# A change to a kernel

A Trainium2 kernel in Tile. Each change is traced through the code before it is run; then its result is given, and at the end why.

## The inputs

The reference program's inputs, by name, type and shape:

~~~text
x: float32 [16, 128, 512]
ctx_512: float32 [16, 128, 128]
L0_ffn_gate_weight: float32 [32, 512]
L0_ffn_e_bias: float32 [32]
L0_ffn_w1: float32 [32, 256, 512]
L0_ffn_w2: float32 [32, 512, 256]
L0_ffn_w3: float32 [32, 256, 512]
L0_ffn_shared_w1: float32 [256, 512]
L0_ffn_shared_w2: float32 [512, 256]
L0_ffn_shared_w3: float32 [256, 512]
~~~

## The kernel

This version passes the check below. Parts that the changes do not touch are left out, as marked.

~~~python
from contextlib import ExitStack, nullcontext
import concourse.bass as bass
import concourse.tile as tile
from concourse import mybir
from concourse.bass import ts
from concourse.masks import make_identity
from concourse._compat import with_exitstack
F32 = mybir.dt.float32
F16 = mybir.dt.float16
I32 = mybir.dt.int32
AF = mybir.ActivationFunctionType
ALU = mybir.AluOpType
AX = mybir.AxisListType
PSUM = bass.MemoryType.PSUM
DRAM = bass.MemoryType.DRAM
P = 128
EPS = 1e-5
HD = 16
G = 4
NG = 8
TOPK_GROUP = 4
SCALING = 2.5
LOWEST = -3.4e38
TOPK = 8
NW = 3
ROOM = [704, 660, 640, 628, 616, 608, 604, 600, 596, 584, 580, 560, 544, 540, 540, 536]
ROOM += [528, 520, 512, 512, 508, 500, 496, 492, 488, 480, 480, 472, 464, 460, 448, 440]
CAPS = (
    [704, 672] + [640] * 3 + [608] * 6 + [576] + [544] * 6 + [512] * 7 + [480] * 5 + [448] * 2
)
ORDER = [18, 0, 11, 1, 29, 2, 3, 4]
ORDER += [r for k in range(6) for r in (5 + k, 12 + k)]
ORDER += [*range(19, 29), 30, 31]
BIG = 32768
WARM = 18
FILL = {-1: 4, 0: 3}
# ... lines 37 to 52 left out
):
    nc = tc.nc
    B, S, D = x.shape
    E, _, ND, I = w1.shape
    NI = I // P
    KV = D // HD // G
    NT = B
    NTB = NT // 4
    TB = 512
    GE = E // NG
    begins = [sum(CAPS[r] for r in ORDER[:k]) for k in range(E + 1)]
    begin_of = {r: begins[k] for k, r in enumerate(ORDER)}
    NS = begins[E] // P
    const = ctx.enter_context(tc.tile_pool(name="const", bufs=1))
    xpool = ctx.enter_context(tc.tile_pool(name="xp", bufs=1))
    xnp = ctx.enter_context(tc.tile_pool(name="xnp", bufs=3))
    dram = ctx.enter_context(tc.tile_pool(name="dram", bufs=1, space=DRAM))
    ident = const.tile([P, P], F32, name="ident")
    xs = [xpool.tile([P, D], F32, tag=f"x{b}", name=f"x{b}") for b in range(B)]
    xnT = [
        xpool.tile([P, ND, TB], F32, tag=f"xnT{k}", name=f"xnT{k}") for k in range(NTB)
    ]
    def layernorm_stats(b, mv):
        st = xnp.tile([P, 6], F32, tag="st", name="st")
        nc.vector.bn_stats(st, xs[b])
        nc.vector.bn_aggr(mv[:, b, :], st)
    def layernorm_rstd(mv, rstd, eng):
        n = mv.shape[1]
        ve = xnp.tile([P, B], F32, tag="ve", name="ve")[:, 0:n]
        eng.tensor_scalar(ve, mv[:, :, 1], EPS, None, ALU.add)
        r = xnp.tile([P, B], I32, tag="r", name="r")[:, 0:n]
        eng.tensor_scalar(
            r, ve.bitcast(I32), -0.5, float(0x5F3759DF), ALU.mult, ALU.add
        )
        r = r.bitcast(F32)
        h = xnp.tile([P, B], F32, tag="h", name="h")[:, 0:n]
        for i in range(3):
            to = rstd if i == 2 else r
            if eng is nc.vector:
                eng.scalar_tensor_tensor(h, r, -0.5, r, ALU.mult, ALU.mult)
                eng.tensor_tensor(h, h, ve, ALU.mult)
                eng.scalar_tensor_tensor(to, h, 1.5, r, ALU.add, ALU.mult)
            else:
                eng.tensor_tensor(h, r, r, ALU.mult)
                eng.tensor_tensor(h, h, ve, ALU.mult)
                eng.tensor_scalar(h, h, -0.5, 1.5, ALU.mult, ALU.add)
                eng.tensor_tensor(to, h, r, ALU.mult)
    def normalized_T(b, mv, rstd, dst, ps_tr):
        xn = xnp.tile([P, D], F32, tag="xn", name="xn")
        nc.vector.tensor_scalar(
            xn, xs[b], mv[:, b, 0:1], rstd[:, b : b + 1], ALU.subtract, ALU.mult
        )
        tr = ps_tr.tile([P, ND, P], F32, tag="tr", name="tr")
        for k in range(ND):
            nc.tensor.transpose(tr[:, k, :], xn[:, ts(k, P)], ident)
        nc.scalar.copy(dst, tr)
        return xn
    rc = ctx.enter_context(tc.tile_pool(name="rc", bufs=1))
    fp = ctx.enter_context(tc.tile_pool(name="fp", bufs=2))
    sap = ctx.enter_context(tc.tile_pool(name="sap", bufs=1))
    mv1 = const.tile([P, B, 2], F32, name="mv1")
    rstd1 = const.tile([P, B], F32, name="rstd1")
    mv2 = const.tile([P, B, 2], F32, name="mv2")
    rstd2 = const.tile([P, B], F32, name="rstd2")
    logits = const.tile([P, NT, E], F32, name="logits")
    gw = const.tile([P, ND, E], F32, name="gw")
    eb = const.tile([P, E], F32, name="eb")
    sup = const.tile([P, 2, ND, I], F32, name="sup")
    sdn = const.tile([P, NI, D], F32, name="sdn")
    rows = dram.tile([NT * P, D + E], F32, name="rows")
    not_small = const.tile([1, 1], I32, name="not_small")
    token = const.tile([P, NS], I32, name="token")
    owner = const.tile([P, E], F32, name="owner")
    owner2 = const.tile([P, E - 1], F32, name="owner2")
    order = const.tile([1, E], I32, name="order")
    limit = const.tile([P, E], F32, name="limit")
    more = const.tile([1, 1], I32, name="more")
    def first_rstd(first, n, eng=nc.vector):
        bs = slice(first, first + n)
        layernorm_rstd(mv1[:, bs, :], rstd1[:, bs], eng)
    def iota(shape, pattern, mult, dtype, name, base=0):
        i = ints.tile(shape, I32, tag="i", name="i")
        nc.gpsimd.iota(i, pattern, base=base, channel_multiplier=mult)
        f = rc.tile(shape, dtype, name=name)
        nc.gpsimd.tensor_copy(f, i)
        return f
    def fixed(shape, dtype, name, value):
        t = rc.tile(shape, dtype, name=name)
        nc.gpsimd.memset(t, value)
        return t
    SYNC = mybir.DependencyInfo(mybir.DependencyClass.Sync, mybir.DependencyReason.DATA)
    ORDERED = {
# ... lines 145 to 151 left out
    table = const.tile([P, 1], F32, name="table")
    nc.vector.memset(table, 0.0)
    wz = const.tile([P, P], F32, name="wz")
    nc.vector.memset(wz, 0.0)
    make_identity(nc, ident)
    ints = ctx.enter_context(tc.tile_pool(name="ints", bufs=2))
# ... lines 158 to 165 left out
    before = fixed([P, P], F16, "before", 0.0)
# ... lines 167 to 175 left out
    def second_rstd(first, n, eng=nc.vector):
        bs = slice(first, first + n)
        layernorm_rstd(mv2[:, bs, :], rstd2[:, bs], eng)
    xn2 = {}
    def gate_rows(b, eng):
        xn = xnp.tile([P, D], F32, tag="xn", name="xn")
        eng.tensor_scalar(
            xn, xs[b], mv2[:, b, 0:1], rstd2[:, b : b + 1], ALU.subtract, ALU.mult
        )
        nc.sync.dma_start(rows[ts(b, P), 0:D], xn)
        xn2[b] = xn
    def gate_turn(b, tr, copy=nc.scalar.copy):
        xn = xn2.pop(b)
        for k in range(ND):
            nc.tensor.transpose(tr[:, k, :], xn[:, ts(k, P)], ident)
        copy(xnT[b // 4][:, :, ts(b % 4, P)], tr)
    def gate_logits(b, ps_lg):
        cols = ts(b % 4, P)
        lg = ps_lg.tile([P, 2 * P], F32, tag="lg", name="lg")[:, 0:E]
        for k in range(ND):
            nc.tensor.matmul(
                lg,
                lhsT=xnT[b // 4][:, k, cols],
                rhs=gw[:, k, :],
                start=(k == 0),
                stop=(k == ND - 1),
            )
        nc.vector.tensor_copy(logits[:, b, :], lg)
    acts = [sap.tile([P, NI, TB], F32, name=f"sa{k}") for k in range(NTB)]
    def shared_up(k, i, bank, later, products):
        g, u = bank(), bank()
        sl = fp.tile([P, TB], F32, tag="ssl", name="ssl")
        for w, acc in ((0, g), (1, u)):
            for d in range(ND):
# ... lines 210 to 216 left out
                if d == ND - 1 and w == 0:
                    later.append(lambda: nc.scalar.activation(sl, g, AF.Silu))
                if d == ND - 1 and w == 1:
                    products.append(
# ... lines 221 to 223 left out
    HP = 2 * HD
    NJ = KV // 2
    quarter = [slice(4 * k, 4 * k + 4) for k in range(NTB)]
    def attention_small():
        with ExitStack() as ph:
            kpool = ph.enter_context(tc.tile_pool(name="kp", bufs=1))
            ap2 = ph.enter_context(tc.tile_pool(name="ap2", bufs=2))
            pp = ph.enter_context(tc.tile_pool(name="pp", bufs=5))
            ps_sc = ph.enter_context(tc.tile_pool(name="ps_sc", bufs=2, space=PSUM))
            ps_x = ph.enter_context(tc.tile_pool(name="ps_x", bufs=1, space=PSUM))
            ps_lg = ph.enter_context(tc.tile_pool(name="ps_lg", bufs=1, space=PSUM))
            ps_oT = ph.enter_context(tc.tile_pool(name="ps_oT", bufs=1, space=PSUM))
            qTs, ps, oTs, xqs = {}, {}, {}, {}
            cn = kpool.tile([P, B, KV * HD], F32, name="cn")
            cTs = kpool.tile([P, B, P], F32, name="cTs")
            def load_keys(k, eng):
                eng.dma_start(
                    cTs[:, quarter[k], :], cT[quarter[k]].rearrange("b e t -> e b t")
                )
            def load_values(k, eng):
                eng.dma_start(
                    cn[:, quarter[k], :], c[quarter[k]].rearrange("b t e -> t b e")
                )
            for half, eng in enumerate((nc.sync, nc.scalar)):
                rows_of_half = slice(half * P // 2, (half + 1) * P // 2)
                eng.dma_start(xs[0][rows_of_half], x[0][rows_of_half])
            nc.sync.dma_start(xs[1], x[1])
            load_keys(0, nc.sync)
            for b in range(2, 4):
                nc.sync.dma_start(xs[b], x[b])
            load_values(0, nc.sync)
            for k in range(1, NTB):
                load_keys(k, nc.sync)
                load_values(k, nc.sync)
                for b in range(4 * k, 4 * k + 4):
                    nc.sync.dma_start(xs[b], x[b])
                if k == 1:
                    nc.sync.dma_start(gw, gwT)
# ... lines 262 to 265 left out
            warm = ps_lg.tile([P, 2 * P], F32, tag="lg", name="warm")[:, 0:P]
            def keep_warm(n):
                for _ in range(n):
                    nc.tensor.matmul(warm, lhsT=wz, rhs=wz, start=True, stop=True)
            keep_warm(WARM)
            nc.scalar.activation(table, table, AF.Exp)
            odd = kpool.tile([P, 2], F32, name="odd")
            for i in range(2):
                nc.vector.tensor_reduce(
                    odd[:, i : i + 1],
                    ident.rearrange("p (j i d) -> p i j d", i=2, d=HD)[:, i],
                    AX.XY,
                    ALU.add,
                )
            kzs = [kpool.tile([P, 4, 2, P], F32, name=f"kz{k}") for k in range(2)]
            vas = [kpool.tile([P, 4, KV, HP], F32, name=f"va{k}") for k in range(2)]
            def keys(k):
                for i in range(2):
                    to, of = kzs[k % 2][:, :, i, :], cTs[:, quarter[k], :]
                    if k == 0:
                        nc.scalar.activation(to, of, AF.Copy, scale=odd[:, i : i + 1])
                    else:
                        nc.gpsimd.tensor_scalar(to, of, odd[:, i : i + 1], None, ALU.mult)
            def fixed_values(k, eng):
                eng.memset(vas[k], 0.0)
                eng.memset(vas[k][:, :, :, HD : HD + 1], 1.0)
            def values_of(k):
                (nc.gpsimd.tensor_copy if k else nc.scalar.copy)(
                    vas[k % 2][:, :, :, 0:HD].rearrange("p b k d -> p (b k) d"),
                    cn[:, quarter[k], :].rearrange("p b (k d) -> p (b k) d", d=HD),
                )
            kn = kpool.tile([P, NTB, 4 * KV], F32, name="kn")
            def key_lengths(k):
                sq = kpool.tile([P, 4 * KV, HD], F32, tag="sq", name="sq")
                nc.scalar.activation(
                    sq.rearrange("p k d -> p (k d)"),
                    cn[:, quarter[k], :].rearrange("p b e -> p (b e)"),
                    AF.Square,
                )
                nc.vector.tensor_reduce(kn[:, k, :], sq, AX.X, ALU.add)
            km = kpool.tile([P, 1], F32, name="km")
            kTs = []
            def longest():
                nc.vector.tensor_reduce(km, kn, AX.XY, ALU.max)
            def longest_turned():
                kTs.append(ps_lg.tile([P, 2 * P], F32, tag="lg", name="kT")[0:1, 0:P])
                nc.tensor.transpose(kTs[0], km, ident)
            def compare_lengths():
                kmax = kpool.tile([1, 1], F32, name="kmax")
                nc.vector.tensor_reduce(kmax, kTs[0], AX.X, ALU.max)
                nc.vector.tensor_scalar(
                    not_small, kmax, 75.0**2 * HD / D, None, ALU.is_ge
                )
            def rows_of(b):
                xqs[b] = ap2.tile([P, G, KV, HD], F32, tag="xq", name="xq")
                nc.vector.tensor_scalar(
                    xqs[b].rearrange("p g k d -> p k g d"),
                    xs[b].rearrange("p (k g d) -> p k g d", g=G, d=HD),
                    mv1[:, b, 0:1],
                    rstd1[:, b : b + 1],
                    ALU.subtract,
                    ALU.mult,
                )
            fixed_values(0, nc.vector)
            layernorm_stats(0, mv1)
            first_rstd(0, 1)
            rows_of(0)
            layernorm_stats(1, mv1)
            keys(0)
            values_of(0)
            H = P // 2
            halves = [slice(h * H, (h + 1) * H) for h in range(2)]
            def transposes(*sets):
                x = ps_x.tile([P, 2, 2, 2, P], F32, tag="x", name="x")
                for s, (of, split, _) in enumerate(sets):
                    for k in range(4):
                        for h, rows in enumerate(halves):
                            if split:
                                to = x[:, h, :, s, ts(k, P // 4)]
                                by = ident[rows, rows].rearrange("p (a b) -> p a b", a=2)
                            else:
                                to = x[:, h, k // 2, s, ts(k % 2, H)]
                                by = ident[rows, rows]
                            nc.tensor.matmul(
                                to,
                                lhsT=of[rows, k, :],
                                rhs=by,
                                start=True,
                                stop=True,
                                is_transpose=True,
                                tile_position=(h * H, 0),
                            )
                for s, (_, _, then) in enumerate(sets):
                    then(x[:, :, :, s])
            def queries(b):
                xn = xqs.pop(b).rearrange("p g k d -> p g (k d)")
                def then(x):
                    qTs[b] = ap2.tile([P, 2, 2, P], F32, tag="qT", name="qT")
                    nc.vector.tensor_copy(qTs[b], x)
                return xn, False, then
            def scores(b, i):
                scs = [ps_sc.tile([P, 2, TB], F32, tag="sc", name="sc") for _ in range(NJ // 2)]
                qT = qTs[b].rearrange("p h r s -> p (h r s)")
                for j in range(NJ):
                    rows = slice(j * HP, (j + 1) * HP)
                    nc.tensor.matmul(
                        scs[j // 2][:, j % 2],
                        lhsT=kzs[b // 4 % 2][rows, b % 4, i, :],
                        rhs=qT[rows],
                        start=True,
                        stop=True,
                        tile_position=(j * HP, 0),
                    )
                for j, sc in enumerate(scs):
                    p = pp.tile([P, 2, TB], F32, tag="p", name="p")
                    nc.scalar.activation(p, sc, AF.Exp, scale=1.0 / HD**0.5)
                    ps[b, i, 2 * j], ps[b, i, 2 * j + 1] = p[:, 0], p[:, 1]
            def values(b, i):
                oT = ps_oT.tile([P, TB], F32, tag="oT", name="oT")
# ... lines 385 to 393 left out
                t = ap2.tile([P, G, P], F32, tag="oTs", name="oTs")
# ... lines 395 to 399 left out
            def add(b, i, o):
                ri = ap2.tile([P, NJ, G], F32, tag="ri", name="ri")
                nc.vector.reciprocal(ri, o[:, :, :, HD])
                at = ap2.tile([P, NJ, G, HD], F32, tag="at", name="at")
                nc.vector.tensor_tensor(
                    at,
                    o[:, :, :, 0:HD],
                    ri.unsqueeze(3).to_broadcast([P, NJ, G, HD]),
                    ALU.mult,
                )
                part = xs[b].rearrange("p (j i g d) -> p i j g d", i=2, g=G, d=HD)[:, i]
                nc.gpsimd.tensor_tensor(part, part, at, ALU.add)
            def added(b, i):
                return (
                    oTs.pop((b, i)),
                    True,
                    lambda x: add(b, i, x.rearrange("p h r (g e) -> p (h r) g e", e=HP)),
                )
            def turn_of(b):
                def then(x):
                    nc.scalar.copy(
                        xnT[b // 4][:, :, ts(b % 4, P)].rearrange(
                            "p (r k) (h s) -> p h r k s", r=2, h=2
                        ),
                        x.rearrange("p h r (k s) -> p h r k s", k=2),
                    )
                return xn2.pop(b).rearrange("p (k d) -> p k d", d=P), False, then
            parts_of = {}
            fold = kpool.tile([P, E], F32, name="fold")
            def fold_of():
                nc.vector.tensor_reduce(
                    fold, ident.rearrange("p (k e) -> p e k", e=E), AX.X, ALU.add
                )
            def gate_parts(b):
                lgT = ps_lg.tile([P, 2 * P], F32, tag="lg", name="lgT")
                for k in range(ND):
                    nc.tensor.matmul(
                        lgT[k * E : (k + 1) * E],
                        lhsT=gw[:, k, :],
                        rhs=xnT[b // 4][:, k, ts(b % 4 // 2, 2 * P)],
                        start=True,
                        stop=True,
                        tile_position=(0, k * E),
                    )
                parts_of[b] = ap2.tile([P, 2 * P], F32, tag="lgTs", name="lgTs")
                nc.scalar.copy(parts_of[b], lgT)
            def gate_sums(b):
                t = parts_of.pop(b)
                lg = ps_lg.tile([P, 2 * P], F32, tag="lg", name="lg2")[:, 0 : 2 * E]
                for i in range(2):
                    nc.tensor.matmul(
                        lg[:, ts(i, E)], lhsT=t[:, ts(i, P)], rhs=fold, start=True, stop=True
                    )
                nc.vector.tensor_copy(
                    logits[:, b : b + 2, :], lg.rearrange("p (b e) -> p b e", e=E)
                )
            items = [(b, i) for b in range(B) for i in range(2)]
            N = len(items)
            head, tail = {}, {}
            def at_head(n, f, *a):
                head.setdefault(n, []).append((f, a))
            def at_tail(n, f, *a):
                tail.setdefault(n, []).append((f, a))
            for b in (2, 3):
                at_head(0, layernorm_stats, b, mv1)
            at_tail(0, first_rstd, 1, 3)
            at_tail(0, rows_of, 1)
            at_tail(1, rows_of, 2)
            for b, n in ((4, 1), (5, 1), (6, 2), (7, 2)):
                at_tail(n, layernorm_stats, b, mv1)
            at_head(3, first_rstd, 4, 4, nc.gpsimd)
            for k in range(2, NTB):
                for m in range(4):
                    at_head(8 * k - 10 + m // 2, layernorm_stats, 4 * k + m, mv1)
                at_head(8 * k - 8, first_rstd, 4 * k, 4, nc.gpsimd)
            for b in range(3, B):
                at_head(2 * b - 3, rows_of, b)
            at_head(3, fixed_values, 1, nc.gpsimd)
            at_head(4, keys, 1)
            at_head(5, values_of, 1)
            for k in range(2, NTB):
                at_head(8 * k - 7, keys, k)
                at_head(8 * k - 6, values_of, k)
            for k in range(NTB):
                at_head(17 + k, key_lengths, k)
            at_head(21, longest)
            at_tail(21, longest_turned)
            at_tail(22, compare_lengths)
            turned, parts, sums = {}, {}, {}
            at_head(4, fold_of)
            for first in range(0, 12, 3):
                for b in range(first, first + 3):
                    at_tail(2 * b + 4, layernorm_stats, b, mv2)
                at_head(2 * first + 9, second_rstd, first, 3, nc.gpsimd)
            for b in range(11):
                n = min(2 * b + 13, b + 21)
                turned[n] = b
                at_head(max(n - 3, b + 19 if b > 8 else 0), gate_rows, b, nc.gpsimd)
            at_head(30, gate_rows, 11, nc.gpsimd)
# ... lines 499 to 501 left out
            at_tail(28, layernorm_stats, 12, mv2)
            at_head(30, layernorm_stats, 13, mv2)
            at_head(30, second_rstd, 12, 2, nc.gpsimd)
            at_tail(31, gate_rows, 12, nc.vector)
            transposes(queries(0))
            keep_warm(FILL[-1])
            for n in range(N):
                for f, a in head.get(n, ()):
                    f(*a)
                scores(*items[n])
                if n == 1:
                    transposes(queries(1))
                if n > 0:
                    values(*items[n - 1])
                if n in parts:
                    gate_parts(parts[n])
                sets = []
                if n % 2 == 0 and 0 < n // 2 < B - 1:
                    sets.append(queries(n // 2 + 1))
                if n > 1:
                    sets.append(added(*items[n - 2]))
                if n in turned:
                    sets.append(turn_of(turned[n]))
                if sets:
                    transposes(*sets)
                keep_warm(FILL.get(n, 0))
                if n in sums:
# ... lines 529 to 531 left out
            gu = ps_sc.tile([P, 2, TB], F32, tag="sc", name="gu")
# ... lines 533 to 535 left out
            def filler(n):
                for _ in range(n):
                    next(matmuls)
            transposes(added(*items[N - 2]), turn_of(11))
            values(*items[N - 1])
            gate_sums(8)
            gate_rows(13, nc.vector)
            both = ps_x.tile([P, 2, ND, P], F32, tag="x", name="tr")
            tr, o = both[:, 0], both[:, 1]
            gate_turn(12, tr)
            last = oTs.pop(items[N - 1])
            for g in range(G):
                nc.tensor.transpose(o[:, g], last[:, g, :], ident)
            add(*items[N - 1], o.rearrange("p g (j e) -> p j g e", e=HP))
            gate_turn(13, tr)
            layernorm_stats(14, mv2)
# ... lines 552 to 555 left out
            layernorm_stats(15, mv2)
            second_rstd(14, 2)
            filler(1)
            gate_parts(12)
            filler(2)
            gate_rows(15, nc.vector)
            gate_rows(14, nc.vector)
            gate_sums(12)
            gate_turn(15, tr)
            gate_turn(14, o, nc.vector.tensor_copy)
            filler(1)
            gate_parts(14)
# ... lines 568 to 570 left out
    def attention_general():
        for b in range(B):
            nc.sync.dma_start(xs[b], x[b])
        with ExitStack() as ph:
            ps_tr = ph.enter_context(tc.tile_pool(name="ps_tr", bufs=1, space=PSUM))
            kpool = ph.enter_context(tc.tile_pool(name="kp", bufs=1))
            ap2 = ph.enter_context(tc.tile_pool(name="ap2", bufs=2))
            ap3 = ph.enter_context(tc.tile_pool(name="ap3", bufs=3))
            ps_sc = ph.enter_context(tc.tile_pool(name="ps_sc", bufs=3, space=PSUM))
            ps_pT = ph.enter_context(tc.tile_pool(name="ps_pT", bufs=2, space=PSUM))
            ps_o = ph.enter_context(tc.tile_pool(name="ps_o", bufs=2, space=PSUM))
            NKB = 2
            kbds = []
            for i in range(NKB):
                kb = kpool.tile([P, ND, 2 * G, P], F32, tag=f"kbd{i}", name=f"kbd{i}")
                (nc.gpsimd if i else nc.vector).memset(kb, 0.0)
                kbds.append(kb)
            def load_bd(b):
                src = cT[b].rearrange("(n k d) t -> d k n t", n=ND, k=2)
                for j in range(2 * G):
                    nc.sync.dma_start(
                        kbds[b % NKB][j * HD : (j + 1) * HD, :, j, :], src[:, j // G]
                    )
            load_bd(0)
            for b in range(B):
                layernorm_stats(b, mv1)
            first_rstd(0, B)
            qTs, vas, scs, pTs, os = {}, {}, {}, {}, {}
            def prepare(b):
                if b > 0:
                    load_bd(b)
                cv = ap3.tile([P, KV * HD], F32, tag="cv", name="cv")
                nc.sync.dma_start(cv, c[b])
                va = ap3.tile([P, KV, HD + 1], F32, tag="va", name="va")
                nc.gpsimd.memset(va[:, :, HD : HD + 1], 1.0)
                nc.gpsimd.tensor_copy(
                    va[:, :, 0:HD], cv.rearrange("p (k d) -> p k d", d=HD)
                )
                qT = ap2.tile([P, ND, P], F32, tag="qT", name="qT")
                normalized_T(b, mv1, rstd1, qT, ps_tr)
                qTs[b], vas[b] = qT, va
            def scores(b, k):
                sc = ps_sc.tile([P, G, P], F32, tag="sc", name="sc")
                nc.tensor.matmul(
                    sc,
                    lhsT=qTs[b][:, k // 2, :],
                    rhs=kbds[b % NKB][:, k // 2, (k % 2) * G : (k % 2 + 1) * G, :],
                    start=True,
                    stop=True,
                )
                mx = ap3.tile([P, G], F32, tag="mx", name="mx")
                nc.vector.tensor_reduce(mx, sc, AX.X, ALU.max)
                ex = ap3.tile([P, G, P], F32, tag="ex", name="ex")
                nc.vector.tensor_tensor(
                    ex, sc, mx.unsqueeze(2).to_broadcast([P, G, P]), ALU.subtract
                )
                nc.scalar.activation(ex, ex, AF.Exp, scale=1.0 / HD**0.5)
                scs[b, k] = ex
            def transposed(b, k):
                ex = scs.pop((b, k))
                pp = ps_pT.tile([P, G, P], F32, tag="pp", name="pp")
                for g in range(G):
                    nc.tensor.transpose(pp[:, g, :], ex[:, g, :], ident)
                pT = ap3.tile([P, G, P], F32, tag="pT", name="pT")
                nc.scalar.copy(pT, pp)
                pTs[b, k] = pT
            HK = KV // 2
            def values(b, k):
                pT = pTs.pop((b, k))
                if k % HK == 0:
                    os[b] = ps_o.tile([P, HK, G, HD + 1], F32, tag="o", name="o")
# ... lines 642 to 650 left out
                if k % HK == HK - 1:
                    of = o.rearrange("p k g e -> p (k g) e")
                    ri = ap2.tile([P, HK * G], F32, tag="ri", name="ri")
                    nc.vector.reciprocal(ri, of[:, :, HD])
                    at = ap2.tile([P, HK * G, HD], F32, tag="at", name="at")
                    nc.vector.tensor_tensor(
                        at,
                        of[:, :, 0:HD],
                        ri.unsqueeze(2).to_broadcast([P, HK * G, HD]),
                        ALU.mult,
                    )
                    half = xs[b][:, ts(k // HK, HK * G * HD)]
                    nc.gpsimd.tensor_tensor(
                        half, half, at.rearrange("p h d -> p (h d)"), ALU.add
                    )
            items = [(b, k) for b in range(B) for k in range(KV)]
            prepare(0)
            for i in range(len(items) + 3):
                if i < len(items):
                    b, k = items[i]
                    if k == KV // 2 and b + 1 < B:
                        prepare(b + 1)
                    scores(b, k)
                if 0 <= i - 2 < len(items):
                    transposed(*items[i - 2])
                if 0 <= i - 3 < len(items):
                    values(*items[i - 3])
        with ExitStack() as ph:
            ps_lg = ph.enter_context(tc.tile_pool(name="ps_lg", bufs=1, space=PSUM))
            ps_tr = ph.enter_context(tc.tile_pool(name="ps_tr", bufs=1, space=PSUM))
            for b in range(B):
                layernorm_stats(b, mv2)
            second_rstd(0, B)
            for b in range(B):
                gate_rows(b, nc.vector)
                gate_turn(b, ps_tr.tile([P, ND, P], F32, tag="tr", name="tr"))
                gate_logits(b, ps_lg)
    def all_weights(comb):
        with tc.tile_pool(name="rt", bufs=1) as rt:
            def new(shape, name):
                return rt.tile(shape, F32, tag=name, name=name)
# ... lines 692 to 697 left out
            NQ = NT * NG
# ... lines 699 to 701 left out
            nc.vector.tensor_tensor(
                hi.rearrange("p q a -> p (q a)"), pair[:, :, 0], pair[:, :, 1], ALU.max
            )
            nc.vector.tensor_tensor(
                lo.rearrange("p q a -> p (q a)"), pair[:, :, 0], pair[:, :, 1], ALU.min
            )
            top = new([P, NQ], "top")
            nc.vector.tensor_tensor(top, hi[:, :, 0], hi[:, :, 1], ALU.max)
            s1 = new([P, NQ], "s1")
            nc.vector.tensor_tensor(s1, hi[:, :, 0], hi[:, :, 1], ALU.min)
            s2 = new([P, NQ], "s2")
            nc.vector.tensor_tensor(s2, lo[:, :, 0], lo[:, :, 1], ALU.max)
            nc.vector.tensor_tensor(s1, s1, s2, ALU.max)
            gs = new([P, NT, NG], "gs")
            nc.vector.tensor_tensor(gs.rearrange("p t q -> p (t q)"), top, s1, ALU.add)
# ... lines 717 to 755 left out
    def rest():
        with ExitStack() as ctx:
            keep = ctx.enter_context(tc.tile_pool(name="keep", bufs=1))
            wp = ctx.enter_context(tc.tile_pool(name="wp", bufs=2))
            comb = keep.tile([P, NT, E], F32, name="comb")
            nc.sync.dma_start(comb, rows.rearrange("(t p) d -> p t d", p=P)[:, :, D:])
            full = [P, NT, E]
            past = keep.tile(full, F32, name="past")
# ... lines 764 to 770 left out
            with tc.tile_pool(name="ps_tr", bufs=2, space=PSUM) as ps_tr:
                for b in range(B):
                    nc.sync.dma_start(xs[b], out[b])
                    xn2[b] = xnp.tile([P, D], F32, tag="xn", name="xn")
                    nc.sync.dma_start(xn2[b], rows[ts(b, P), 0:D])
                    gate_turn(b, ps_tr.tile([P, ND, P], F32, tag="tr", name="tr"))
            def expert_sum(up, dn, e=None):
                for k in range(NTB):
                    a = wp.tile([P, NI, TB], F32, tag="a", name="a")
                    for i in range(NI):
                        gu = [ps_gu.tile([P, TB], F32, tag="gu", name="gu") for _ in range(2)]
# ... lines 782 to 790 left out
                        sl = wp.tile([P, TB], F32, tag="sl", name="sl")
                        nc.scalar.activation(sl, gu[0], AF.Silu)
                        nc.vector.tensor_tensor(a[:, i, :], sl, gu[1], ALU.mult)
                    for b in range(4 * k, 4 * k + 4):
                        y = ps_y.tile([P, D], F32, tag="y", name="y")
# ... lines 796 to 815 left out
            with tc.If(flag > 0):
                attention_general()
                all_weights(comb)
                with ExitStack() as ph:
                    ps_gu = ph.enter_context(tc.tile_pool(name="ps_gu", bufs=4, space=PSUM))
                    ps_y = ph.enter_context(tc.tile_pool(name="ps_y", bufs=2, space=PSUM))
                    expert_sum(sup, sdn)
            with ExitStack() as ph:
                ps_gu = ph.enter_context(tc.tile_pool(name="ps_gu", bufs=4, space=PSUM))
                ps_y = ph.enter_context(tc.tile_pool(name="ps_y", bufs=2, space=PSUM))
                for e in range(E):
                    up = wp.tile([P, 2, ND, I], F32, tag="up", name="up")
                    dn = wp.tile([P, NI, D], F32, tag="dn", name="dn")
# ... lines 829 to 833 left out
    def slot_tokens(b, sr, sq, tile_q, tok, oh, engine, meanwhile=()):
        n = tile_q.shape[1]
        hr = oh.tile([P, TOPK, P], F16, tag="hr", name="hr")
        hq = oh.tile([P, TOPK, n], F16, tag="hq", name="hq")
# ... lines 838 to 844 left out
        ht = oh.tile([P, TOPK, P], F16, tag="ht", name="ht")
        nc.scalar.activation(ht, hr, AF.Copy, scale=token1[:, b : b + 1])
# ... lines 847 to 860 left out
    def finish_tokens(token, tok, oh):
        empty = oh.tile(list(tok.shape), F32, tag="empty", name="empty")
        nc.vector.tensor_scalar(empty, tok, 0.5, float(2 * NT * P), ALU.is_lt, ALU.mult)
        nc.vector.scalar_tensor_tensor(token, tok, -1.0, empty, ALU.add, ALU.add)
    def experts(ups, in_order, later, products):
# ... lines 866 to 868 left out
        wp = ctx.enter_context(tc.tile_pool(name="wp", bufs=1))
        wup = [wp.tile([P, 2, ND, I], F32, name=f"wup{r}") for r in range(NW)]
        wdn = [wp.tile([P, NI, D], F32, name=f"wdn{r}") for r in range(NW)]
        NG_BUF = 8
        xgs = [wp.tile([P, D + E], F32, name=f"xg{r}") for r in range(NG_BUF)]
        for t in xgs:
            nc.gpsimd.memset(t, 0.0)
        ranked = wp.tile([E, 2, E + 1], F32, name="ranked")
        rank_at = wp.tile([E, E], F32, name="rank_at")
# ... lines 878 to 883 left out
        in_next = wp.tile([P, E - 1], F32, name="in_next")
# ... lines 885 to 888 left out
        outside = wp.tile([P, E - 1], F32, name="outside")
# ... lines 890 to 892 left out
        token2 = wp.tile([P, E - 1], I32, name="token2")
        ps_y = ctx.enter_context(tc.tile_pool(name="ps_y", bufs=1, space=PSUM))
        ps_z = ctx.enter_context(tc.tile_pool(name="ps_z", bufs=1, space=PSUM))
        ps_gu = ctx.enter_context(tc.tile_pool(name="ps_gu", bufs=2, space=PSUM, side="right"))
        ps_rt = early.enter_context(tc.tile_pool(name="ps_rt", bufs=1, space=PSUM))
        ps_sm = early.enter_context(tc.tile_pool(name="ps_sm", bufs=2, space=PSUM))
        oh = early.enter_context(tc.tile_pool(name="oh", bufs=2))
        tok = ps_rt.tile([P, NS], F32, tag="tok", name="tok")
# ... lines 901 to 917 left out
        def bank():
            return ps_gu.tile([P, TB], F32, tag="gu", name="gu")
        def all_ups():
            for k, i in ups:
                yield from shared_up(k, i, bank, later, products)
        matmuls = all_ups()
        def up_matmuls(n):
            for _ in range(n):
                next(matmuls, None)
        def route():
            rt = early.enter_context(tc.tile_pool(name="rt", bufs=1))
            def new(shape, name, dtype=F32, home=None):
                return rt.tile(shape, dtype, tag=home or name, name=name)
# ... lines 931 to 942 left out
            NQ = NT * NG
# ... lines 944 to 1013 left out
            small = ps_sm.tile([P, 512], F32, tag="small", name="count")
# ... lines 1015 to 1044 left out
            rank = ps_rt.tile([P, NT, E], F32, tag="rank", name="rank")
            nc.tensor.matmul(rank, lhsT=before, rhs=sel, start=True, stop=False)
            for b in range(NT - 1):
# ... lines 1048 to 1054 left out
                if b == 3:
                    small2 = ps_sm.tile([P, 512], F32, tag="small", name="places")
# ... lines 1057 to 1120 left out
            def flags():
                over = new([1, E], "over")
                nc.vector.tensor_copy(over, count[0:1])
                nc.vector.tensor_tensor(over, over, cap[0:1], ALU.subtract)
                most = new([1, 1], "most")
                nc.vector.tensor_reduce(most, over, AX.X, ALU.max)
                nc.vector.scalar_tensor_tensor(
                    more, most, float(ROOM[0]), not_small, ALU.is_gt, ALU.max
                )
                nc.vector.tensor_tensor(owner2, owner[:, 1:], owner[:, : E - 1], ALU.subtract)
                nc.vector.tensor_tensor(owner2, owner2, in_next, ALU.mult)
                nc.vector.tensor_tensor(owner2, owner2, owner[:, : E - 1], ALU.add)
            def weights():
                nc.vector.scalar_tensor_tensor(
                    comb,
                    comb,
                    SCALING,
                    sm.unsqueeze(2).to_broadcast([P, NT, E]),
                    ALU.mult,
                    ALU.mult,
                )
                nc.sync.dma_start(rows.rearrange("(t p) d -> p t d", p=P)[:, :, D:], comb)
            return sr, sq, weights, flags
        def shared_down(b):
            y = (ps_y, ps_z)[b % 2].tile([P, D], F32, tag="y", name="y")
            for i in range(NI):
                nc.tensor.matmul(
                    y,
                    lhsT=acts[b // 4][:, i, ts(b % 4, P)],
                    rhs=sdn[:, i, :],
                    start=(i == 0),
                    stop=(i == NI - 1),
                )
            products.append(lambda: add_down(b, y))
        def add_down(b, y):
            nc.vector.tensor_tensor(xs[b], y, xs[b], ALU.add)
            nc.sync.dma_start(out[b], xs[b])
# ... lines 1158 to 1196 left out
        ps_x = ctx.enter_context(tc.tile_pool(name="ps_x", bufs=2, space=PSUM))
        tp = ctx.enter_context(tc.tile_pool(name="tp", bufs=3))
# ... lines 1199 to 1206 left out
        def parts(j):
            for n, (k, first, end) in enumerate(pieces):
                a, b = max(first, j * P), min(end, (j + 1) * P)
                if a < b:
                    yield n, a - j * P, b - j * P, a - first
        xg, yws = {}, {}
        wt = wp.tile([P, NS], F32, name="wt")
        def gather(j):
            t = xgs[j % NG_BUF]
            nc.gpsimd.indirect_dma_start(
                out=t,
                out_offset=None,
                in_=rows[:, :],
                in_offset=bass.IndirectOffsetOnAxis(ap=token[:, j : j + 1], axis=0),
                bounds_check=NT * P - 1,
                oob_is_err=False,
            )
            xg[j] = t
        H = P // 2
        NX = 4
        def turn(js):
            trs = [
                ps_x.tile([P, 2, 2, ND, H], F32, tag="trx", name="trx")
# ... lines 1230 to 1246 left out
        def turned(j, tr, copy):
# ... lines 1248 to 1263 left out
            own = tp.tile([P, E], F32, tag="own", name="own")
# ... lines 1265 to 1272 left out
        def up(n, i, w, banks):
# ... lines 1274 to 1276 left out
            acc = banks[w] = pool.tile([P, TB], F32, tag=("y" if pool is ps_z else "gu"), name="gu")
# ... lines 1278 to 1285 left out
            if w == 0:
                banks[2] = tp.tile([P, TB], F32, tag="sl", name="sl")
# ... lines 1288 to 1292 left out
        def columns(a, b):
            m = next(m for m in (P, P // 2, P // 4) if a % m == b % m == 0)
            while a < b:
                yield a, a + m
                a += m
        sent = {}
        def send(j, k, a, b):
# ... lines 1300 to 1312 left out
            for of in sent.get(k - 1, []):
                tc.add_manual_dep(ins, of.name, SYNC, reason="the place before")
            sent[k].append(ins)
        waiting = []
        def down(j, ps_y=ps_y):
            y = ps_y.tile([P, D], F32, tag="y", name="y")
# ... lines 1319 to 1333 left out
            yws[j] = tp.tile([P, D], F32, tag="yw", name="yw", bufs=4)
# ... lines 1335 to 1349 left out
        def gather_next():
            nonlocal n_gathered
            while n_gathered < min(NS, n_turned + NG_BUF):
                gather(n_gathered)
                n_gathered += 1
        def turn_next(n):
            nonlocal n_turned
            js = range(n_turned, min(n_turned + n, NS))
            gather_next()
            turn(js)
            n_turned += len(js)
        def slices_of(n):
            end = pieces[n][2]
            return -(-end // P), end // P
# ... lines 1364 to 1406 left out
):
# ... lines 1408 to 1410 left out
    def rows_inner(w):
        w = np.asarray(w)
        *lead, rows, k = w.shape
        w = w.reshape(*lead, rows, k // P, P)
        n = len(lead)
        return np.ascontiguousarray(w.transpose(*range(n), n + 2, n + 1, n))
# ... lines 1417 to 1432 left out
    for name, a in ins.items():
        arrays[f"in_{name}_dram"] = a
        args.append(
            nc.dram_tensor(
# ... lines 1437 to 1439 left out
    args.append(
        nc.dram_tensor("out_0_dram", ins["x"].shape, F32, kind="ExternalOutput").ap()
# ... lines 1442 to 1447 left out
~~~

## The check

Each version is built for the chip and then run in the instruction-level simulator with its race detector on. The run must end, and the outputs must be finite and agree with the reference within bounds. A version can fail by a data race, a semaphore race, a deadlock, NaN or inf, wrong values, a read of memory that it has not written, or a refusal by the build. The simulator fills memory that was never written with NaN and refuses most reads of bytes that still belong to an earlier tile. Tile gives a tile its slot at its first write; tiles of one tag take their slots in the order in which the code first writes them, while other ready work may be reordered; a deadlock over slots is found when the kernel is built.

## Change 1, to the kernel above

~~~diff
--- before.py
+++ after.py
@@ -72,14 +72,13 @@
     xnT = [
         xpool.tile([P, ND, TB], F32, tag=f"xnT{k}", name=f"xnT{k}") for k in range(NTB)
     ]
-    def layernorm_stats(b, mv):
+    def layernorm_stats(b, norm):
         st = xnp.tile([P, 6], F32, tag="st", name="st")
         nc.vector.bn_stats(st, xs[b])
-        nc.vector.bn_aggr(mv[:, b, :], st)
-    def layernorm_rstd(mv, rstd, eng):
-        n = mv.shape[1]
+        nc.vector.bn_aggr(mv[:, norm[b], :], st)
+    def layernorm_rstd(first, n, eng=nc.vector):
         ve = xnp.tile([P, B], F32, tag="ve", name="ve")[:, 0:n]
-        eng.tensor_scalar(ve, mv[:, :, 1], EPS, None, ALU.add)
+        eng.tensor_scalar(ve, mv[:, first : first + n, 1], EPS, None, ALU.add)
         r = xnp.tile([P, B], I32, tag="r", name="r")[:, 0:n]
         eng.tensor_scalar(
             r, ve.bitcast(I32), -0.5, float(0x5F3759DF), ALU.mult, ALU.add
@@ -87,7 +86,7 @@
         r = r.bitcast(F32)
         h = xnp.tile([P, B], F32, tag="h", name="h")[:, 0:n]
         for i in range(3):
-            to = rstd if i == 2 else r
+            to = rstd[:, first : first + n] if i == 2 else r
             if eng is nc.vector:
                 eng.scalar_tensor_tensor(h, r, -0.5, r, ALU.mult, ALU.mult)
                 eng.tensor_tensor(h, h, ve, ALU.mult)
@@ -97,11 +96,12 @@
                 eng.tensor_tensor(h, h, ve, ALU.mult)
                 eng.tensor_scalar(h, h, -0.5, 1.5, ALU.mult, ALU.add)
                 eng.tensor_tensor(to, h, r, ALU.mult)
-    def normalized_T(b, mv, rstd, dst, ps_tr):
+    def normalized(out, of, b, norm, eng=nc.vector):
+        n = norm[b]
+        eng.tensor_scalar(out, of, mv[:, n, 0:1], rstd[:, n : n + 1], ALU.subtract, ALU.mult)
+    def normalized_T(b, dst, ps_tr):
         xn = xnp.tile([P, D], F32, tag="xn", name="xn")
-        nc.vector.tensor_scalar(
-            xn, xs[b], mv[:, b, 0:1], rstd[:, b : b + 1], ALU.subtract, ALU.mult
-        )
+        normalized(xn, xs[b], b, FIRST)
         tr = ps_tr.tile([P, ND, P], F32, tag="tr", name="tr")
         for k in range(ND):
             nc.tensor.transpose(tr[:, k, :], xn[:, ts(k, P)], ident)
@@ -110,10 +110,10 @@
     rc = ctx.enter_context(tc.tile_pool(name="rc", bufs=1))
     fp = ctx.enter_context(tc.tile_pool(name="fp", bufs=2))
     sap = ctx.enter_context(tc.tile_pool(name="sap", bufs=1))
-    mv1 = const.tile([P, B, 2], F32, name="mv1")
-    rstd1 = const.tile([P, B], F32, name="rstd1")
-    mv2 = const.tile([P, B, 2], F32, name="mv2")
-    rstd2 = const.tile([P, B], F32, name="rstd2")
+    mv = const.tile([P, 2 * B, 2], F32, name="mv")
+    rstd = const.tile([P, 2 * B], F32, name="rstd")
+    FIRST = [*range(12), *range(15, 19)]
+    SECOND = [*range(12, 15), *range(19, 2 * B)]
     logits = const.tile([P, NT, E], F32, name="logits")
     gw = const.tile([P, ND, E], F32, name="gw")
     eb = const.tile([P, E], F32, name="eb")
@@ -127,9 +127,6 @@
     order = const.tile([1, E], I32, name="order")
     limit = const.tile([P, E], F32, name="limit")
     more = const.tile([1, 1], I32, name="more")
-    def first_rstd(first, n, eng=nc.vector):
-        bs = slice(first, first + n)
-        layernorm_rstd(mv1[:, bs, :], rstd1[:, bs], eng)
     def iota(shape, pattern, mult, dtype, name, base=0):
         i = ints.tile(shape, I32, tag="i", name="i")
         nc.gpsimd.iota(i, pattern, base=base, channel_multiplier=mult)
@@ -173,15 +170,10 @@
     tri = fixed([P, NG, NG], F16, "tri", 0.0)
     for i in range(1, NG):
         nc.gpsimd.memset(tri[:, i, 0:i], 1.0)
-    def second_rstd(first, n, eng=nc.vector):
-        bs = slice(first, first + n)
-        layernorm_rstd(mv2[:, bs, :], rstd2[:, bs], eng)
     xn2 = {}
     def gate_rows(b, eng):
         xn = xnp.tile([P, D], F32, tag="xn", name="xn")
-        eng.tensor_scalar(
-            xn, xs[b], mv2[:, b, 0:1], rstd2[:, b : b + 1], ALU.subtract, ALU.mult
-        )
+        normalized(xn, xs[b], b, SECOND, eng)
         nc.sync.dma_start(rows[ts(b, P), 0:D], xn)
         xn2[b] = xn
     def gate_turn(b, tr, copy=nc.scalar.copy):
@@ -279,13 +271,10 @@
                 )
             kzs = [kpool.tile([P, 4, 2, P], F32, name=f"kz{k}") for k in range(2)]
             vas = [kpool.tile([P, 4, KV, HP], F32, name=f"va{k}") for k in range(2)]
-            def keys(k):
-                for i in range(2):
-                    to, of = kzs[k % 2][:, :, i, :], cTs[:, quarter[k], :]
-                    if k == 0:
-                        nc.scalar.activation(to, of, AF.Copy, scale=odd[:, i : i + 1])
-                    else:
-                        nc.gpsimd.tensor_scalar(to, of, odd[:, i : i + 1], None, ALU.mult)
+            def keys(k, i):
+                nc.scalar.activation(
+                    kzs[k % 2][:, :, i, :], cTs[:, quarter[k], :], AF.Copy, scale=odd[:, i : i + 1]
+                )
             def fixed_values(k, eng):
                 eng.memset(vas[k], 0.0)
                 eng.memset(vas[k][:, :, :, HD : HD + 1], 1.0)
@@ -318,20 +307,19 @@
                 )
             def rows_of(b):
                 xqs[b] = ap2.tile([P, G, KV, HD], F32, tag="xq", name="xq")
-                nc.vector.tensor_scalar(
+                normalized(
                     xqs[b].rearrange("p g k d -> p k g d"),
                     xs[b].rearrange("p (k g d) -> p k g d", g=G, d=HD),
-                    mv1[:, b, 0:1],
-                    rstd1[:, b : b + 1],
-                    ALU.subtract,
-                    ALU.mult,
+                    b,
+                    FIRST,
                 )
             fixed_values(0, nc.vector)
-            layernorm_stats(0, mv1)
-            first_rstd(0, 1)
+            layernorm_stats(0, FIRST)
+            layernorm_rstd(0, 1)
             rows_of(0)
-            layernorm_stats(1, mv1)
-            keys(0)
+            layernorm_stats(1, FIRST)
+            for i in range(2):
+                keys(0, i)
             values_of(0)
             H = P // 2
             halves = [slice(h * H, (h + 1) * H) for h in range(2)]
@@ -361,7 +349,7 @@
                 xn = xqs.pop(b).rearrange("p g k d -> p g (k d)")
                 def then(x):
                     qTs[b] = ap2.tile([P, 2, 2, P], F32, tag="qT", name="qT")
-                    nc.vector.tensor_copy(qTs[b], x)
+                    nc.scalar.copy(qTs[b], x)
                 return xn, False, then
             def scores(b, i):
                 scs = [ps_sc.tile([P, 2, TB], F32, tag="sc", name="sc") for _ in range(NJ // 2)]
@@ -461,47 +449,47 @@
             def at_tail(n, f, *a):
                 tail.setdefault(n, []).append((f, a))
             for b in (2, 3):
-                at_head(0, layernorm_stats, b, mv1)
-            at_tail(0, first_rstd, 1, 3)
+                at_head(0, layernorm_stats, b, FIRST)
+            at_tail(0, layernorm_rstd, 1, 3)
             at_tail(0, rows_of, 1)
             at_tail(1, rows_of, 2)
             for b, n in ((4, 1), (5, 1), (6, 2), (7, 2)):
-                at_tail(n, layernorm_stats, b, mv1)
-            at_head(3, first_rstd, 4, 4, nc.gpsimd)
-            for k in range(2, NTB):
-                for m in range(4):
-                    at_head(8 * k - 10 + m // 2, layernorm_stats, 4 * k + m, mv1)
-                at_head(8 * k - 8, first_rstd, 4 * k, 4, nc.gpsimd)
+                at_tail(n, layernorm_stats, b, FIRST)
+            at_head(3, layernorm_rstd, 4, 4, nc.gpsimd)
+            for b in range(8, B):
+                at_head(2 * b - 11 if b < 12 else 2 * b - 13, layernorm_stats, b, FIRST)
             for b in range(3, B):
                 at_head(2 * b - 3, rows_of, b)
             at_head(3, fixed_values, 1, nc.gpsimd)
-            at_head(4, keys, 1)
+            at_head(4, keys, 1, 0)
+            at_head(5, keys, 1, 1)
             at_head(5, values_of, 1)
             for k in range(2, NTB):
-                at_head(8 * k - 7, keys, k)
+                for i in range(2):
+                    at_head(8 * k - 7 + 2 * i, keys, k, i)
                 at_head(8 * k - 6, values_of, k)
             for k in range(NTB):
-                at_head(17 + k, key_lengths, k)
+                at_head(8 + 2 * k, key_lengths, k)
             at_head(21, longest)
             at_tail(21, longest_turned)
             at_tail(22, compare_lengths)
             turned, parts, sums = {}, {}, {}
             at_head(4, fold_of)
-            for first in range(0, 12, 3):
-                for b in range(first, first + 3):
-                    at_tail(2 * b + 4, layernorm_stats, b, mv2)
-                at_head(2 * first + 9, second_rstd, first, 3, nc.gpsimd)
+            for b in range(14):
+                at_tail(2 * b + 4, layernorm_stats, b, SECOND)
+            for n, group in ((9, (8, 7)), (15, (15, 7)), (21, (22, 3)), (27, (25, 3)), (31, (28, 2))):
+                at_head(n, layernorm_rstd, *group, nc.gpsimd)
             for b in range(11):
                 n = min(2 * b + 13, b + 21)
                 turned[n] = b
-                at_head(max(n - 3, b + 19 if b > 8 else 0), gate_rows, b, nc.gpsimd)
-            at_head(30, gate_rows, 11, nc.gpsimd)
+                if b < 9:
+                    at_head(n - 3, gate_rows, b, nc.gpsimd)
+                else:
+                    at_head(n - 1, gate_rows, b, nc.vector)
+            at_head(31, gate_rows, 11, nc.vector)
             for b in range(0, 8, 2):
                 parts[2 * b + 16], sums[2 * b + 17] = b, b
             parts[31] = 8
-            at_tail(28, layernorm_stats, 12, mv2)
-            at_head(30, layernorm_stats, 13, mv2)
-            at_head(30, second_rstd, 12, 2, nc.gpsimd)
             at_tail(31, gate_rows, 12, nc.vector)
             transposes(queries(0))
             keep_warm(FILL[-1])
@@ -516,10 +504,10 @@
                 if n in parts:
                     gate_parts(parts[n])
                 sets = []
+                if n > 1:
+                    sets.append(added(*items[n - 2]))
                 if n % 2 == 0 and 0 < n // 2 < B - 1:
                     sets.append(queries(n // 2 + 1))
-                if n > 1:
-                    sets.append(added(*items[n - 2]))
                 if n in turned:
                     sets.append(turn_of(turned[n]))
                 if sets:
@@ -542,19 +530,19 @@
             gate_rows(13, nc.vector)
             both = ps_x.tile([P, 2, ND, P], F32, tag="x", name="tr")
             tr, o = both[:, 0], both[:, 1]
-            gate_turn(12, tr)
             last = oTs.pop(items[N - 1])
             for g in range(G):
                 nc.tensor.transpose(o[:, g], last[:, g, :], ident)
             add(*items[N - 1], o.rearrange("p g (j e) -> p j g e", e=HP))
+            gate_turn(12, tr)
             gate_turn(13, tr)
-            layernorm_stats(14, mv2)
+            layernorm_stats(14, SECOND)
             gate_parts(10)
             filler(1)
             gate_sums(10)
             nc.scalar.activation(table, table, AF.Sigmoid)
-            layernorm_stats(15, mv2)
-            second_rstd(14, 2)
+            layernorm_stats(15, SECOND)
+            layernorm_rstd(SECOND[14], 2)
             filler(1)
             gate_parts(12)
             filler(2)
@@ -593,8 +581,9 @@
                     )
             load_bd(0)
             for b in range(B):
-                layernorm_stats(b, mv1)
-            first_rstd(0, B)
+                layernorm_stats(b, FIRST)
+            for first, n in ((0, 12), (15, 4)):
+                layernorm_rstd(first, n)
             qTs, vas, scs, pTs, os = {}, {}, {}, {}, {}
             def prepare(b):
                 if b > 0:
@@ -607,7 +596,7 @@
                     va[:, :, 0:HD], cv.rearrange("p (k d) -> p k d", d=HD)
                 )
                 qT = ap2.tile([P, ND, P], F32, tag="qT", name="qT")
-                normalized_T(b, mv1, rstd1, qT, ps_tr)
+                normalized_T(b, qT, ps_tr)
                 qTs[b], vas[b] = qT, va
             def scores(b, k):
                 sc = ps_sc.tile([P, G, P], F32, tag="sc", name="sc")
@@ -679,8 +668,9 @@
             ps_lg = ph.enter_context(tc.tile_pool(name="ps_lg", bufs=1, space=PSUM))
             ps_tr = ph.enter_context(tc.tile_pool(name="ps_tr", bufs=1, space=PSUM))
             for b in range(B):
-                layernorm_stats(b, mv2)
-            second_rstd(0, B)
+                layernorm_stats(b, SECOND)
+            for first, n in ((12, 3), (19, 13)):
+                layernorm_rstd(first, n)
             for b in range(B):
                 gate_rows(b, nc.vector)
                 gate_turn(b, ps_tr.tile([P, ND, P], F32, tag="tr", name="tr"))
~~~

### Trace

1. Hunks in order.
   - `layernorm_stats(b, norm)` writes `mv[:, norm[b], :]`. `layernorm_rstd(first, n, eng)` reads `mv[:, first : first + n, 1]` and writes the same span of `rstd`.
   - `normalized` replaces three inline `tensor_scalar` calls.
   - `mv` [P, 32, 2] and `rstd` [P, 32] replace four const tiles. `FIRST` and `SECOND` map rows to slots. `first_rstd` and `second_rstd` go.
   - `keys(k, i)` is ScalarE for every k, one half a call. `queries` copies PSUM to `qT` on ScalarE.
   - The head/tail schedule of stats, rstd, keys, key lengths and gate rows is redrawn.
   - `added` precedes `queries` in `sets`. In the end part `gate_turn(12, tr)` follows `add`.
   - `attention_general` uses spans (0,12), (15,4), then (12,3), (19,13).

2. Slot map. `FIRST = [*range(12), *range(15, 19)]` has 12 + 4 = 16 entries: b 0..11 at slots 0..11, b 12..15 at 15..18. `SECOND = [*range(12, 15), *range(19, 2 * B)]` has 3 + 13 = 16: b 0..2 at 12..14, b 3..15 at 19..31. They are disjoint and fill 32 slots. The const bytes equal the old four tiles' payload (32·2 + 32 floats). Scratch `ve`, `r`, `h` are [P, 16], and the largest span is 13, so every slice fits.

3. Are the closures bound in time? `normalized` and the stats functions name `mv` and `rstd`, and their callers name `FIRST` and `SECOND`; all four are assigned in the enclosing function before any of the calls printed. The parameter `out` in `normalized` shadows only locally. The operands are [P,1] fp32 scalars in SBUF, fit for VectorE and GpSimd alike. Nothing fails here.

4. Coverage of the rstd spans in `attention_small`: (0,1), (1,3), (4,4), then (8,7) = 8..14, (15,7) = 15..21, (22,3), (25,3), (28,2), and `SECOND[14]` = 30 with 2. Together they are 0..31, each slot once. Each slot therefore gets exactly one chance, and its stats must come earlier in program order, because Tile draws its read-after-write edges from the order of the trace.

5. Early spans. Slot 0: `layernorm_stats(0, FIRST)` precedes `layernorm_rstd(0, 1)`. Slots 1..3: b = 1 before the loop, b = 2, 3 at head 0, rstd at tail 0. Slots 4..7: tails 1, 1, 2, 2, rstd at head 3. All are written first.

6. Span (8,7) at head 9. Are slots 8..14 written by then? SECOND 0, 1, 2 go to `at_tail(2 * b + 4, ...)`: tails 4, 6, 8, in time. FIRST 8..11 go to `at_head(2 * b - 11 if b < 12 else 2 * b - 13, ...)`: b = 8 gives 5, b = 9 gives 7, b = 10 gives 9, b = 11 gives 11. Head 9 holds `layernorm_stats(10)` before the rstd, since it was registered earlier, so slot 10 is in time. Slot 11 is not: its `bn_aggr` is issued at head 11, two iterations after `eng.tensor_scalar(ve, mv[:, first : first + n, 1], EPS, ...)` at head 9 reads it.

7. Could something else have written slot 11? `FIRST[11]` = 11 is the only map entry to it, and no other printed `layernorm_stats` call in this path names b = 11 with `FIRST`. The old code had stats for 8..11 at heads 6, 6, 7, 7 with the rstd at head 8, so it was covered. `mv` is a new name, so an unchanged left-out line cannot initialise it in this scope. `const` has bufs=1 with no earlier tile shown to fill it. `attention_general` is called under `tc.If(flag > 0)` in `rest`, not ahead of this loop in what is printed.

8. Could Tile repair the order? The write at head 11 comes after the read in the trace, so the dependency is write-after-read: the `bn_aggr` is held behind the GpSimd read. The read precedes the write on every schedule. Slot 11 then holds only the simulator's NaN fill.

9. Span (15,7) at head 15. FIRST 12..15 by `2 * b - 13`: heads 11, 13, 15, 17. b = 14 is registered before the rstd at head 15, but b = 15 (slot 18) comes at head 17. SECOND 3, 4, 5 at tails 10, 12, 14 are in time. Slot 18 is a second read of unwritten bytes, by the same mechanism.

10. Consequence of step 6: `ve` column 3 is NaN, `h` and `rstd[:, 11]` follow, and `rows_of(11)` at head 2·11 − 3 = 19 multiplies by it. Nothing recomputes slot 11. The first event is the read itself, ahead of any NaN in an output.

11. Remaining spans. (22,3) at head 21: SECOND 6..8 at tails 16, 18, 20. (25,3) at 27: tails 22, 24, 26. (28,2) at 31: tails 28, 30. All hold. The statistics at tail 2b+4 follow `added` of item 2b+1 at n = 2b+3.

12. `gate_rows` against rstd: b = 0 at head 10 after 9; b = 3 at 16 after 15; b = 6 at 22 after 21; b = 9 at 29 after 27; b = 12 at tail 31 after head 31. `xn` has three buffers: at head 31 only b = 10 and 11 are live, and 10 is turned in that iteration before b = 12 is allocated. No slot cycle.

13. `keys` for k = 2 at heads 9 and 11 overwrite `kzs[0]`, last used by b = 3 at n = 7 and next by b = 8 at n = 16. k = 3 at 17 and 19 overwrite `kzs[1]`, last used at n = 15, next at 24. `key_lengths` at 8, 10, 12, 14 precede `longest` at 21. The ScalarE copy of `x` to `qT` reads PSUM and writes SBUF, which the Trainium skill's PSUM page permits to ScalarE.

14. The general path's spans (0,12), (15,4), (12,3), (19,13) each follow stats for all 16 rows, so they close.

15. Forecast: the rstd at head 9 consumes `mv` slot 11 before its only writer at head 11, certain on every schedule; slot 18 repeats it at head 15. A read of never-written memory should be met first, with NaN as its spread.

Verdict before the run: it reads memory that it has not written, or goes out of bounds (chance of passing: 4 in 100).

### Result

The version read memory that it had not written, or went out of bounds.

~~~text
RuntimeError: Attempt to read data for sbuf tensor mv_96 (id: 27) accessed memory that's partially uninitialized
~~~

## Trying a fix

Step 6 found this fault: `mv_96` is the tile `mv`, partially uninitialized at slot 11; step 9 names slot 18. With the spans kept as they are, the repair must supply both statistics by heads 9 and 15. Delaying the spans to heads 11 and 17 would strand `gate_rows` 0 and 3 at heads 10 and 16.

~~~diff
--- before.py
+++ after.py
@@ -458,5 +458,5 @@
             at_head(3, layernorm_rstd, 4, 4, nc.gpsimd)
             for b in range(8, B):
-                at_head(2 * b - 11 if b < 12 else 2 * b - 13, layernorm_stats, b, FIRST)
+                at_head(2 * b - 13 if b < 12 else 2 * b - 15, layernorm_stats, b, FIRST)
             for b in range(3, B):
                 at_head(2 * b - 3, rows_of, b)
~~~

Rows 8 to 11 now get statistics at heads 3, 5, 7, 9, and rows 12 to 15 at heads 9, 11, 13, 15. They are registered before the spans at heads 9 and 15, so every slot is written before it is read. No tile or byte is added, and every statistic still precedes the additions to its `xs` row. The remaining risk is a second fault in the redrawn end part, hidden until now. Chance of passing: 90 in 100.

The patched version passed the check.

The run confirms that the patched order passes; the patched version was not run on a chip. The patch cures the fault and keeps the packed spans. It moves all eight statistics two iterations earlier, though only rows 11 and 15 were late, so moving those two alone would serve; no run tested either move alone. "partially uninitialized at slot 11" reads too much into the message, which names no slot: that number comes from the code.

## Why change 1 failed

The rule that decides the case comes from the code, and the message fits it: every slot that a `layernorm_rstd` span reads must have been written by `layernorm_stats` earlier in the code. Before the change each rstd call covered rows of one norm, and the loop over k placed the statistics of each group of four one or two iterations ahead of its rstd.

A chip would be harmed, by the code: `rstd[:, 11]` would be computed from whatever bytes lay in slot 11 of `mv`, and `rows_of(11)` at head 19 uses it with no recomputation between.

The trace in hindsight. Step 6 decided it, with step 8 showing that no reordering could help. One statement is too wide. Step 10: "Nothing recomputes slot 11" does not hold for the whole kernel, because `attention_general` runs `layernorm_rstd(first, n)` over (0, 12); it holds for `attention_small`, which is where `rows_of(11)` reads it. The second fault, slot 18 in step 9, is absent from the patched version, which writes it at head 15. The first result settles that the read is met before any NaN in an output. Step 12's order of the turn and tail 31 within an iteration rests partly on left-out lines.

To carry over. When statistics of several rows are packed into shared slots and normalised in spans, list for each span the iteration that writes every slot in it, and compare each with the iteration and registration order of the span's read.
